# A change to a kernel

A Trainium2 kernel in Tile. Each change is traced through the code before it is run; then its result is given, and at the end why.

## The inputs

From the reference program:

~~~python
kernel_name = 'mk_flamingo_gated_d2_seqx_r8_fbb3c4'
~~~

The reference program's inputs, by name, type and shape:

~~~text
x: float32 [16, 128, 256]
ctx_2048: float32 [16, 128, 256]
g_xattn: float32 [2]
g_ffn: float32 [2]
L0_ffn_W_syn: float32 [1024, 256]
L0_ffn_b_syn: float32 [1024]
L0_ffn_W_out: float32 [256, 1024]
L0_ffn_b_out: float32 [256]
L0_ffn_gamma: float32 [256]
L0_ffn_beta: float32 [256]
L1_xattn_ssm_kernel: float32 [16, 256]
L1_xattn_D: float32 [16]
L1_ffn_gate_w: float32 [64, 256]
L1_ffn_w_gate_up: float32 [64, 352, 256]
L1_ffn_w_down: float32 [64, 256, 176]
L1_ffn_ws_gate_up: float32 [704, 256]
L1_ffn_ws_down: float32 [256, 352]
~~~

## The kernel

This version passes the check below. Parts that the changes do not touch are left out, as marked.

~~~python
from contextlib import ExitStack
import concourse.bass as bass
import concourse.tile as tile
from concourse import mybir
from concourse.masks import make_identity
from concourse._compat import with_exitstack
FP = mybir.dt.float32
AF = mybir.ActivationFunctionType
ALU = mybir.AluOpType
AX = mybir.AxisListType
PSUM = bass.MemoryType.PSUM
DRAM = bass.MemoryType.DRAM
P = 128
B, S, D = 16, 128, 256
GB = 4
NG = B // GB
GT = GB * S
NC = D // P
N_SYN = 1024
NSC = N_SYN // P
TOP_SYN = max(1, int(N_SYN * (1.0 - 0.9)))
H, HD = 16, 8
E, TOP_K, FFN = 64, 6, 176
SHARED = 2 * FFN
ROUTED_CH = E * FFN // P
MOE_CH = ROUTED_CH + -(-SHARED // P)
W_COLS = 3 * D
EPS = 1e-5
ROUND = 12582912.0
LOWEST = -3.0e38
def bcast(ap, axis, n):
    out = ap.unsqueeze(axis)
# ... lines 33 to 40 stand in the diff
    cx: bass.AP,
    g_xattn: bass.AP,
    g_ffn: bass.AP,
    w_syn_t: bass.AP,
    b_syn: bass.AP,
    w_out_t: bass.AP,
    b_out: bass.AP,
    gamma: bass.AP,
    beta: bass.AP,
    conv_pad: bass.AP,
    conv_d: bass.AP,
    gate_t: bass.AP,
    moe_w: bass.AP,
    out: bass.AP,
):
    nc = tc.nc
    const = ctx.enter_context(tc.tile_pool(name="const", bufs=1))
    grp = ctx.enter_context(tc.tile_pool(name="grp", bufs=2))
    one = ctx.enter_context(tc.tile_pool(name="one", bufs=1))
    work = ctx.enter_context(tc.tile_pool(name="work", bufs=2))
    small = ctx.enter_context(tc.tile_pool(name="small", bufs=4))
    wts = ctx.enter_context(tc.tile_pool(name="wts", bufs=4))
    moe = ctx.enter_context(tc.tile_pool(name="moe", bufs=3))
    dram = ctx.enter_context(tc.tile_pool(name="dram", bufs=2, space=DRAM))
    ps_a = ctx.enter_context(tc.tile_pool(name="ps_a", bufs=2, space=PSUM))
    ps_m = ctx.enter_context(tc.tile_pool(name="ps_m", bufs=2, space=PSUM))
    ps_o = ctx.enter_context(tc.tile_pool(name="ps_o", bufs=1, space=PSUM))
    def psum(name):
        return ps_a.tile([P, 512], FP, tag="ps", name=name)
    def load_group(g):
        xs = one.tile([P, GB, D], FP, tag="xs", name=f"xs_{g}")
        cs = one.tile([P, GB, D], FP, tag="cs", name=f"cs_{g}")
        b0 = g * GB
        nc.sync.dma_start(xs, x[b0 : b0 + GB].rearrange("b s d -> s b d"))
        nc.sync.dma_start(cs, cx[b0 : b0 + GB].rearrange("b s d -> s b d"))
        return xs, cs
    first = load_group(0)
    ident = const.tile([P, P], FP, name="ident")
    make_identity(nc, ident)
    flip = const.tile([P, P], FP, name="flip")
    nc.gpsimd.memset(flip, 0.0)
    nc.gpsimd.affine_select(
        out=flip,
        in_=flip,
        compare_op=ALU.not_equal,
        fill=1.0,
        base=-(P - 1),
        pattern=[[1, P]],
        channel_multiplier=1,
    )
    ones = const.tile([P, P], FP, name="ones")
    nc.vector.memset(ones, 1.0)
    eps = const.tile([P, 1], FP, name="eps")
    nc.vector.memset(eps, EPS)
    gates = const.tile([P, 4], FP, name="gates")
    nc.sync.dma_start(gates[:, 0:2], g_xattn.partition_broadcast(P))
    nc.sync.dma_start(gates[:, 2:4], g_ffn.partition_broadcast(P))
    tg = const.tile([P, 4], FP, name="tg")
    nc.scalar.activation(tg, gates, AF.Tanh)
    tg_attn0, tg_attn1 = tg[:, 0:1], tg[:, 1:2]
    tg_ffn0, tg_ffn1 = tg[:, 2:3], tg[:, 3:4]
    ws = const.tile([P, NC, N_SYN], FP, name="ws")
    wo = const.tile([P, NSC, D], FP, name="wo")
    bs_b = const.tile([P, N_SYN], FP, name="bs_b")
    bo_b = const.tile([P, D], FP, name="bo_b")
    gam_b = const.tile([P, D], FP, name="gam_b")
    bet_b = const.tile([P, D], FP, name="bet_b")
    gate_w = const.tile([P, NC, E], FP, name="gate_w")
    toe = const.tile([P, H, 2, P], FP, name="toe")
    cd_b = const.tile([P, H], FP, name="cd_b")
    raw = one.tile([P, 2 * NC * N_SYN + H * 2 * P], FP, tag="kv", name="raw")
    n_w = NC * N_SYN
    ws_raw = raw[:, :n_w].rearrange("p (c n) -> p c n", c=NC)
    wo_raw = raw[:, n_w : 2 * n_w].rearrange("p (c d) -> p c d", c=NSC)
    hankel = raw[:, 2 * n_w :].rearrange("p (h c) -> p h c", h=H)
# ... lines 116 to 131 left out
    sums = const.tile([P, 2], FP, name="sums")
    for i, w_raw in enumerate((ws_raw, wo_raw)):
# ... lines 134 to 136 left out
    tot = psum("tot")
    nc.tensor.matmul(tot[:, :2], ones, sums, start=True, stop=True)
    scale = const.tile([P, 2], FP, name="scale")
    nc.vector.tensor_scalar_mul(scale, tot[:, :2], 1.0 / (N_SYN * D))
    inv = const.tile([P, 2], FP, name="inv")
    nc.vector.tensor_scalar_add(inv, scale, 1e-8)
    nc.vector.reciprocal(inv, inv)
    for i, (w_raw, q, eng) in enumerate(
        ((ws_raw, ws, nc.vector), (wo_raw, wo, nc.gpsimd))
    ):
# ... lines 147 to 153 left out
    for h0 in range(0, H, 2):
        pt = psum(f"pt_{h0}")
# ... lines 156 to 169 left out
    def norm_scales(src, tag):
        st = small.tile([P, GB, 6], FP, tag="st", name=f"st_{tag}")
        mv = small.tile([P, GB, 2], FP, tag="mv", name=f"mv_{tag}")
        for j in range(GB):
            nc.vector.bn_stats(st[:, j, :], src[:, j, :])
        for j in range(GB):
            nc.vector.bn_aggr(mv[:, j, :], st[:, j, :])
        rs = small.tile([P, GB], FP, tag="rs", name=f"rs_{tag}")
        nc.scalar.activation(rs, mv[:, :, 1], AF.Sqrt, bias=eps)
        nc.vector.reciprocal(rs, rs)
        return mv, rs
    def layernorm(src, tag):
        mv, rs = norm_scales(src, tag)
        y = work.tile([P, GB, D], FP, tag="ln", name=f"ln_{tag}")
        for j in range(GB):
            nc.vector.tensor_scalar(
                y[:, j, :], src[:, j, :], mv[:, j, 0:1], rs[:, j : j + 1],
                ALU.subtract, ALU.mult,
            )
        return y
    def transposed(src, name):
        pt = psum(name)
        for c in range(NC):
            nc.tensor.transpose(
                pt[:, c * P : (c + 1) * P], src[:, c * P : (c + 1) * P], ident
            )
        return pt[:, : NC * P].rearrange("p (c t) -> p c t", c=NC)
    def before_moe(g, loaded, result):
        xs, cs = loaded
        ctx_t = one.tile([P, NC, GB, S], FP, tag="ctx_t", name=f"ctx_t_{g}")
        q1 = layernorm(xs, f"q_{g}")
        x1 = one.tile([P, GB, D], FP, tag="x1", name=f"x1_{g}")
# ... lines 202 to 214 left out
            nmax = small.tile([P, NC], FP, tag="nmax", name=f"nmax_{g}_{j}")
            nc.vector.tensor_reduce(nmax, psc, AX.X, ALU.max)
            nc.vector.tensor_scalar_mul(nmax, nmax, -(D**-0.5))
            ex = work.tile([P, NC, D], FP, tag="ex", name=f"ex_{g}_{j}")
            den = small.tile([P, NC], FP, tag="den", name=f"den_{g}_{j}")
# ... lines 220 to 229 left out
            vt = work.tile([P, NC, S], FP, tag="vt", name=f"vt_{g}_{j}")
# ... lines 231 to 242 left out
        h1 = layernorm(x1, f"h_{g}")
        yield
        yn = one.tile([P, GB, D], FP, tag="yn", name=f"yn_{g}")
        for j in range(GB):
            pt = transposed(h1[:, j, :], f"pht_{g}_{j}")
            h1t = work.tile([P, NC, S], FP, tag="h1t", name=f"h1t_{g}_{j}")
# ... lines 249 to 263 left out
            hb = work.tile([P, D], FP, tag="hb", name=f"hb_{g}_{j}")
            nc.gpsimd.tensor_tensor(hb, h1[:, j, :], bo_b, ALU.add)
            yield
            rest = work.tile([P, N_SYN], FP, tag="rest", name=f"rest_{g}_{j}")
            src, left = z, TOP_SYN
            while True:
                m8 = small.tile([P, 8], FP, tag="m8", name=f"m8_{g}_{j}_{left}")
# ... lines 271 to 276 left out
            thr = small.tile([P, 1], FP, tag="thr", name=f"thr_{g}_{j}")
            nc.vector.tensor_scalar_max(thr, m8[:, left - 1 : left], 0.0)
            hid = work.tile([P, N_SYN], FP, tag="rest", name=f"hid_{g}_{j}")
            nc.vector.scalar_tensor_tensor(hid, z, thr, z, ALU.is_ge, ALU.mult)
            hid_t = work.tile([P, NSC, P], FP, tag="hid_t", name=f"hid_t_{g}_{j}")
# ... lines 282 to 300 left out
        x2 = x1
# ... lines 302 to 306 left out
        q3 = layernorm(x2, f"q3_{g}")
        q3t = one.tile([P, NC, GB, S], FP, tag="q3t", name=f"q3t_{g}")
# ... lines 309 to 312 left out
        kv = one.tile([P, NC, H, GB, HD * HD], FP, tag="kv", name=f"kv_{g}")
# ... lines 314 to 323 left out
        o3t = one.tile([P, NC, GB, S], FP, tag="yn", name=f"o3t_{g}")
# ... lines 325 to 331 left out
            pr = work.tile([P, NC * GB, HD, HD], FP, tag="pr", name=f"pr_{g}_{h}")
# ... lines 333 to 346 left out
        x3 = grp.tile([P, GB, D], FP, tag="x3", name=f"x3_{g}")
# ... lines 348 to 355 left out
        h4 = layernorm(x3, f"h4_{g}")
        h4t = grp.tile([P, NC, GT], FP, tag="h4t", name=f"h4t_{g}")
# ... lines 358 to 368 left out
            nm = small.tile([P, 1], FP, tag="nm", name=f"nm_{g}_{j}")
            nc.vector.tensor_reduce(nm, pl[:, :E], AX.X, ALU.max, negate=True)
            sc2 = work.tile([P, E + 2], FP, tag="sc", name=f"sc_{g}_{j}")
            nc.gpsimd.memset(sc2[:, E:], -2.0)
            sc = sc2[:, :E]
            sd = small.tile([P, 1], FP, tag="sd", name=f"sd_{g}_{j}")
# ... lines 375 to 377 left out
            t8 = small.tile([P, 8], FP, tag="t8", name=f"t8_{g}_{j}")
            nc.vector.max(t8, sc)
            tsum = small.tile([P, 1], FP, tag="tsum", name=f"tsum_{g}_{j}")
# ... lines 381 to 384 left out
            mk = work.tile([P, E + 2], FP, tag="mk", name=f"mk_{g}_{j}")
# ... lines 386 to 396 left out
    def experts(g, x3, h4t, comb_d):
        acc = [ps_o.tile([P, GT], FP, tag=f"acc{c}", name=f"acc{c}_{g}") for c in range(NC)]
        def down(ch, w, act):
            for c in range(NC):
                nc.tensor.matmul(
                    acc[c],
                    w[:, 2 * D + c * P : 2 * D + (c + 1) * P],
                    act,
                    start=(ch == 0),
                    stop=(ch == MOE_CH - 1),
                )
        last = None
        for ch in range(MOE_CH):
# ... lines 410 to 412 left out
            if routed:
                cw = wts.tile([P, GT], FP, tag="cw", name=f"cw_{g}_{ch}")
                f = ch * P
                while f < (ch + 1) * P:
                    e = f // FFN
                    n = min((e + 1) * FFN, (ch + 1) * P) - f
                    r = f - ch * P
                    nc.sync.dma_start(
                        cw[r : r + n, :], comb_d[e : e + 1, :].to_broadcast([n, GT])
                    )
                    f += n
            pg = ps_m.tile([P, GT], FP, tag="pg", name=f"pg_{g}_{ch}")
            pu = ps_m.tile([P, GT], FP, tag="pu", name=f"pu_{g}_{ch}")
            for k, pd in enumerate((pg, pu)):
                for c in range(NC):
                    at = k * D + c * P
                    nc.tensor.matmul(
                        pd,
                        w[:, at : at + P],
                        h4t[:, c, :],
                        start=(c == 0),
                        stop=(c == NC - 1),
                    )
            act = moe.tile([P, GT], FP, tag="act", name=f"act_{g}_{ch}")
            sg = moe.tile([P, GT], FP, tag="sg", name=f"sg_{g}_{ch}")
            nc.scalar.activation(sg, pg, AF.Silu)
            if routed:
                nc.gpsimd.tensor_tensor(sg, sg, cw, ALU.mult)
            nc.vector.tensor_tensor(act, pu, sg, ALU.mult)
            if last is not None:
                down(*last)
            last = (ch, w, act)
            yield
        down(*last)
        acc_s = one.tile([P, NC, GT], FP, tag="acc_s", name=f"acc_s_{g}")
        nc.scalar.copy(acc_s[:, 0, :], acc[0])
        nc.vector.tensor_copy(acc_s[:, 1, :], acc[1])
        res = one.tile([P, GB, D], FP, tag="res", name=f"res_{g}")
        for j in range(GB):
            pt = psum(f"pres_{g}_{j}")
            for c in range(NC):
                nc.tensor.transpose(
                    pt[:, c * P : (c + 1) * P], acc_s[:, c, j * S : (j + 1) * S], ident
                )
            nc.vector.scalar_tensor_tensor(
                res[:, j, :], pt[:, :D], tg_ffn1, x3[:, j, :], ALU.mult, ALU.add
            )
        nc.sync.dma_start(
            out[g * GB : (g + 1) * GB].rearrange("b s d -> s b d"), res
        )
        yield
    result = {}
    for _ in before_moe(0, first, result):
        pass
    for g in range(NG):
        ahead = iter(())
        if g + 1 < NG:
            ahead = before_moe(g + 1, load_group(g + 1), result)
        for _ in experts(g, *result.pop(g)):
            next(ahead, None)
# ... lines 473 to 478 stand in the diff
              L1_ffn_w_gate_up, L1_ffn_w_down, L1_ffn_ws_gate_up, L1_ffn_ws_down):
    import numpy as np
    pad = MOE_CH * P - E * FFN - SHARED
    def hidden_units(routed, shared):
        rows = np.concatenate([routed.reshape(-1, D), shared, np.zeros((pad, D), routed.dtype)])
        return rows.reshape(MOE_CH, P, D)
    w1, s1 = np.asarray(L1_ffn_w_gate_up), np.asarray(L1_ffn_ws_gate_up)
    w2, s2 = np.asarray(L1_ffn_w_down), np.asarray(L1_ffn_ws_down)
    parts = []
    for rows in (hidden_units(w1[:, :FFN], s1[:SHARED]), hidden_units(w1[:, FFN:], s1[SHARED:])):
        parts.append(rows.reshape(MOE_CH, P, NC, P).transpose(0, 3, 2, 1).reshape(MOE_CH, P, D))
    parts.append(hidden_units(w2.transpose(0, 2, 1), s2.T))
    kernel_rows = np.asarray(L1_xattn_ssm_kernel)
    return {
        "x": x,
        "cx": ctx_2048,
        "g_xattn": g_xattn,
        "g_ffn": g_ffn,
        "w_syn_t": np.asarray(L0_ffn_W_syn).T,
        "b_syn": L0_ffn_b_syn,
        "w_out_t": np.asarray(L0_ffn_W_out).T,
        "b_out": L0_ffn_b_out,
        "gamma": L0_ffn_gamma,
        "beta": L0_ffn_beta,
        "conv_pad": np.pad(kernel_rows, ((0, 0), (P - 1, 1))),
        "conv_d": L1_xattn_D,
        "gate_t": np.asarray(L1_ffn_gate_w).T,
        "moe_w": np.concatenate(parts, axis=2),
    }
def kernel(**inputs):
    import numpy as _np
    import concourse.bacc as _bacc
    import concourse.tile as _tile
    from concourse import mybir as _mybir
    from concourse.bass_utils import run_bass_kernel_spmd as _run
    nc = _bacc.Bacc("TRN2", target_bir_lowering=False, num_devices=1)
    arrays, args = {}, []
    for name, a in _laid_out(**inputs).items():
        a = _np.ascontiguousarray(a)
        arrays[f"in_{name}_dram"] = a
        args.append(nc.dram_tensor(f"in_{name}_dram", a.shape, _mybir.dt.from_np(a.dtype), kind="ExternalInput").ap())
    for i, (shape, dtype) in enumerate(_OUTS):
        dt = _mybir.dt.from_np(_np.dtype(dtype))
        args.append(nc.dram_tensor(f"out_{i}_dram", shape, dt, kind="ExternalOutput").ap())
    with _tile.TileContext(nc) as tc:
        flamingo_gated_kernel(tc, *args)
    r = _run(nc, [arrays], core_ids=[0])
    got = tuple(r.results[0][f"out_{i}_dram"] for i in range(len(_OUTS)))
    return got[0]
~~~

## The check

Each version is built for the chip and then run in the instruction-level simulator with its race detector on. The run must end, and the outputs must be finite and agree with the reference within bounds. A version can fail by a data race, a semaphore race, a deadlock, NaN or inf, wrong values, a read of memory that it has not written, or a refusal by the build. The simulator fills memory that was never written with NaN and refuses most reads of bytes that still belong to an earlier tile. Tile gives a tile its slot at its first write; tiles of one tag take their slots in the order in which the code first writes them, while other ready work may be reordered; a deadlock over slots is found when the kernel is built.

## Change 1, to the kernel above

~~~diff
--- before.py
+++ after.py
@@ -33,8 +33,20 @@
     shape = list(out.shape)
     shape[axis] = n
     return out.to_broadcast(shape)
+CAP = 256
+SEG = 384
+OVER = 4
+ROW = D + E + 1
+DUMP = B * S
+ALL = B * S + P
+NT = B * S // P
+FA = 112
+FB = FFN - FA
+SYNC = mybir.DependencyInfo(mybir.DependencyClass.Sync, mybir.DependencyReason.DATA)
+I32 = mybir.dt.int32
+GU = 4 * FFN
 @with_exitstack
-def flamingo_gated_kernel(
+def general_path(
     ctx: ExitStack,
     tc: tile.TileContext,
     x: bass.AP,
@@ -473,6 +485,761 @@
             next(ahead, None)
         for _ in ahead:
             pass
+@with_exitstack
+def flamingo_gated_kernel(ctx: ExitStack, tc: tile.TileContext, *args):
+    flag = fast_path(tc, *args)
+    with tc.If(flag != 0):
+        general_path(tc, *args)
+@with_exitstack
+def fast_path(
+    ctx: ExitStack,
+    tc: tile.TileContext,
+    x: bass.AP,
+    cx: bass.AP,
+    g_xattn: bass.AP,
+    g_ffn: bass.AP,
+    w_syn_t: bass.AP,
+    b_syn: bass.AP,
+    w_out_t: bass.AP,
+    b_out: bass.AP,
+    gamma: bass.AP,
+    beta: bass.AP,
+    conv_pad: bass.AP,
+    conv_d: bass.AP,
+    gate_t: bass.AP,
+    moe_w: bass.AP,
+    out: bass.AP,
+):
+    nc = tc.nc
+    dram = ctx.enter_context(tc.tile_pool(name="f_dram", bufs=1, space=DRAM))
+    keep = ctx.enter_context(tc.tile_pool(name="f_keep", bufs=1))
+    wts = ctx.enter_context(tc.tile_pool(name="f_wts", bufs=4))
+    slots_d = dram.tile([(E + 1) * SEG, ROW], FP, name="slots_d")
+    acc_d = [dram.tile([ALL, D], FP, name=f"acc{k}_d") for k in range(2)]
+    flag_d = dram.tile([1, 1], I32, name="flag_d")
+    ident = keep.tile([P, P], FP, name="ident")
+    make_identity(nc, ident)
+    blank = keep.tile([P, ROW], FP, name="blank")
+    nc.gpsimd.memset(blank, 0.0)
+    nc.gpsimd.iota(
+        blank[:, D + E :].bitcast(I32), pattern=[[0, 1]], base=DUMP, channel_multiplier=1
+    )
+    n_fill = (E + 1) * SEG // P
+    slots_by_tile = slots_d.rearrange("(t p) r -> p t r", p=P)
+    fill_ins = []
+    for t0 in range(0, n_fill, 65):
+        n = min(65, n_fill - t0)
+        fill_ins.append(
+            nc.scalar.dma_start(
+                slots_by_tile[:, t0 : t0 + n, :], bcast(blank, 1, n)
+            )
+        )
+    nc.scalar.dma_start(
+        acc_d[1].rearrange("(t p) d -> p t d", p=P), bcast(blank[:, :D], 1, ALL // P)
+    )
+    nc.scalar.dma_start(acc_d[0][DUMP:, :], blank[:, :D])
+    by_expert = []
+    for e in range(E):
+        we = dram.tile([P, GU], FP, name=f"we_{e}")
+        by_expert.append(we)
+        for f0, n_f in ((0, FA), (FA, FB)):
+            done = 0
+            while done < n_f:
+                ch, r = divmod(e * FFN + f0 + done, P)
+                n = min(P - r, n_f - done)
+                src = moe_w[ch, :, : 2 * D].rearrange("p (k c u) -> p k c u", k=2, c=NC)
+                if f0 == 0:
+                    to = we[:, : 4 * FA].rearrange("p (k u) -> p k u", k=4)
+                    nc.sync.dma_start(
+                        to[:, :, done : done + n],
+                        src.rearrange("p k c u -> p (k c) u")[:, :, r : r + n],
+                    )
+                else:
+                    to = we[:, 4 * FA :].rearrange("p (c k u) -> p c k u", c=NC, k=2)
+                    for c in range(NC):
+                        nc.sync.dma_start(
+                            to[:, c, :, done : done + n], src[:, :, c, r : r + n]
+                        )
+                done += n
+    scatters = []
+    marks = keep.tile([P, E], FP, name="marks")
+    first_slot = keep.tile([P, E], FP, name="first_slot")
+    nc.gpsimd.iota(
+        first_slot, pattern=[[SEG, E]], base=1, channel_multiplier=0,
+        allow_small_or_imprecise_dtypes=True,
+    )
+    ones = keep.tile([P, P], FP, name="ones")
+    nc.vector.memset(ones, 1.0)
+    with ExitStack() as front:
+        pool = lambda name, bufs, **k: front.enter_context(
+            tc.tile_pool(name=name, bufs=bufs, **k)
+        )
+        const = pool("f_const", 1)
+        grp = pool("f_grp", 2)
+        one = pool("f_one", 1)
+        work = pool("f_work", 2)
+        small = pool("f_small", 4)
+        rows_p = pool("f_rows", 6)
+        ps_a = pool("f_ps", 4, space=PSUM)
+        ps_m = pool("f_psm", 2, space=PSUM)
+        def psum(name):
+            return ps_a.tile([P, 512], FP, tag="ps", name=name)
+        def load_group(g):
+            xs = grp.tile([P, GB, D], FP, tag="xs", name=f"xs_{g}")
+            cs = grp.tile([P, GB, D], FP, tag="cs", name=f"cs_{g}")
+            b0 = g * GB
+            nc.sync.dma_start(xs, x[b0 : b0 + GB].rearrange("b s d -> s b d"))
+            nc.sync.dma_start(cs, cx[b0 : b0 + GB].rearrange("b s d -> s b d"))
+            return xs, cs
+        first = load_group(0)
+        flip = const.tile([P, P], FP, name="flip")
+        nc.gpsimd.memset(flip, 0.0)
+        nc.gpsimd.affine_select(
+            out=flip,
+            in_=flip,
+            compare_op=ALU.not_equal,
+            fill=1.0,
+            base=-(P - 1),
+            pattern=[[1, P]],
+            channel_multiplier=1,
+        )
+        before = const.tile([P, P], FP, name="before")
+        nc.gpsimd.affine_select(
+            out=before,
+            in_=ones,
+            compare_op=ALU.is_gt,
+            fill=0.0,
+            base=0,
+            pattern=[[1, P]],
+            channel_multiplier=-1,
+        )
+        nc.gpsimd.affine_select(
+            out=marks,
+            in_=first_slot,
+            compare_op=ALU.is_equal,
+            fill=0.0,
+            base=0,
+            pattern=[[0, E]],
+            channel_multiplier=1,
+        )
+        eps = const.tile([P, 1], FP, name="eps")
+        nc.vector.memset(eps, EPS)
+        gates = const.tile([P, 4], FP, name="gates")
+        nc.sync.dma_start(gates[:, 0:2], g_xattn.partition_broadcast(P))
+        nc.sync.dma_start(gates[:, 2:4], g_ffn.partition_broadcast(P))
+        tg = const.tile([P, 4], FP, name="tg")
+        nc.scalar.activation(tg, gates, AF.Tanh)
+        tg_attn0, tg_attn1 = tg[:, 0:1], tg[:, 1:2]
+        tg_ffn0, tg_ffn1 = tg[:, 2:3], tg[:, 3:4]
+        ws = const.tile([P, NC, N_SYN], FP, name="ws")
+        wo = const.tile([P, NSC, D], FP, name="wo")
+        bs_b = const.tile([P, N_SYN], FP, name="bs_b")
+        bo_b = const.tile([P, D], FP, name="bo_b")
+        gam_b = const.tile([P, D], FP, name="gam_b")
+        bet_b = const.tile([P, D], FP, name="bet_b")
+        gate_w = const.tile([P, NC, E], FP, name="gate_w")
+        toe = const.tile([P, H, 2, P], FP, name="toe")
+        cd_b = const.tile([P, H], FP, name="cd_b")
+        n_sh = MOE_CH - ROUTED_CH
+        shw = const.tile([P, n_sh, W_COLS], FP, name="shw")
+        setup = tc.tile_pool(name="f_setup", bufs=1)
+        with setup as once:
+            raw = once.tile([P, 2 * NC * N_SYN + H * 2 * P], FP, name="raw")
+            n_w = NC * N_SYN
+            ws_raw = raw[:, :n_w].rearrange("p (c n) -> p c n", c=NC)
+            wo_raw = raw[:, n_w : 2 * n_w].rearrange("p (c d) -> p c d", c=NSC)
+            hankel = raw[:, 2 * n_w :].rearrange("p (h c) -> p h c", h=H)
+            nc.sync.dma_start(ws_raw, w_syn_t.rearrange("(c p) n -> p c n", p=P))
+            nc.sync.dma_start(wo_raw, w_out_t.rearrange("(c p) d -> p c d", p=P))
+            nc.sync.dma_start(bs_b, b_syn.partition_broadcast(P))
+            nc.sync.dma_start(bo_b, b_out.partition_broadcast(P))
+            nc.sync.dma_start(gam_b, gamma.partition_broadcast(P))
+            nc.sync.dma_start(bet_b, beta.partition_broadcast(P))
+            nc.sync.dma_start(gate_w, gate_t.rearrange("(c p) e -> p c e", p=P))
+            nc.sync.dma_start(cd_b, conv_d.partition_broadcast(P))
+            nc.sync.dma_start(
+                hankel,
+                bass.AP(
+                    tensor=conv_pad.tensor,
+                    offset=0,
+                    ap=[[1, P], [conv_pad.shape[1], H], [1, 2 * P]],
+                ),
+            )
+            nc.sync.dma_start(shw, moe_w[ROUTED_CH:].rearrange("c p w -> p c w"))
+            sums = const.tile([P, 2], FP, name="sums")
+            for i, w_raw in enumerate((ws_raw, wo_raw)):
+                nc.vector.tensor_reduce(
+                    sums[:, i : i + 1], w_raw, AX.XY, ALU.add, apply_absolute_value=True
+                )
+            tot = psum("tot")
+            nc.tensor.matmul(tot[:, :2], ones, sums, start=True, stop=True)
+            scale = const.tile([P, 2], FP, name="scale")
+            nc.vector.tensor_scalar_mul(scale, tot[:, :2], 1.0 / (N_SYN * D))
+            inv = const.tile([P, 2], FP, name="inv")
+            nc.vector.tensor_scalar_add(inv, scale, 1e-8)
+            nc.vector.reciprocal(inv, inv)
+            for i, (w_raw, q, eng) in enumerate(
+                ((ws_raw, ws, nc.vector), (wo_raw, wo, nc.gpsimd))
+            ):
+                eng.tensor_scalar(q, w_raw, inv[:, i : i + 1], 1.0, ALU.mult, ALU.min)
+                eng.tensor_scalar(q, q, -1.0, ROUND, ALU.max, ALU.add)
+                eng.tensor_scalar(q, q, ROUND, scale[:, i : i + 1], ALU.subtract, ALU.mult)
+                eng.tensor_tensor(q, q, w_raw, ALU.subtract)
+                eng.tensor_tensor(q, q, w_raw, ALU.add)
+            nc.vector.tensor_scalar_mul(gam_b, gam_b, tg_ffn0)
+            nc.vector.tensor_scalar_mul(bet_b, bet_b, tg_ffn0)
+            for h0 in range(0, H, 2):
+                pt = psum(f"pt_{h0}")
+                nc.tensor.matmul(
+                    pt,
+                    flip,
+                    hankel[:, h0 : h0 + 2, :].rearrange("p h c -> p (h c)"),
+                    start=True,
+                    stop=True,
+                )
+                nc.scalar.copy(toe[:, h0 : h0 + 2].rearrange("p h k l -> p (h k l)"), pt)
+            for h in range(H):
+                nc.vector.scalar_tensor_tensor(
+                    toe[:, h, 0, :], ident, cd_b[:, h : h + 1], toe[:, h, 0, :],
+                    ALU.mult, ALU.add,
+                )
+        kv_p = pool("f_kv", 2)
+        def norm_scales(src, tag):
+            st = small.tile([P, GB, 6], FP, tag="st", name=f"st_{tag}")
+            mv = small.tile([P, GB, 2], FP, tag="mv", name=f"mv_{tag}")
+            for j in range(GB):
+                nc.vector.bn_stats(st[:, j, :], src[:, j, :])
+            for j in range(GB):
+                nc.vector.bn_aggr(mv[:, j, :], st[:, j, :])
+            rs = small.tile([P, GB], FP, tag="rs", name=f"rs_{tag}")
+            nc.scalar.activation(rs, mv[:, :, 1], AF.Sqrt, bias=eps)
+            nc.vector.reciprocal(rs, rs)
+            return mv, rs
+        def layernorm(src, tag):
+            mv, rs = norm_scales(src, tag)
+            y = work.tile([P, GB, D], FP, tag="ln", name=f"ln_{tag}")
+            for j in range(GB):
+                nc.vector.tensor_scalar(
+                    y[:, j, :], src[:, j, :], mv[:, j, 0:1], rs[:, j : j + 1],
+                    ALU.subtract, ALU.mult,
+                )
+            return y
+        def transposed(src, name):
+            pt = psum(name)
+            for c in range(NC):
+                nc.tensor.transpose(
+                    pt[:, c * P : (c + 1) * P], src[:, c * P : (c + 1) * P], ident
+                )
+            return pt[:, : NC * P].rearrange("p (c t) -> p c t", c=NC)
+        def group(g, loaded):
+            xs, cs = loaded
+            ctx_t = grp.tile([P, NC, GB, S], FP, tag="ctx_t", name=f"ctx_t_{g}")
+            q1 = layernorm(xs, f"q_{g}")
+            x1 = grp.tile([P, GB, D], FP, tag="x1", name=f"x1_{g}")
+            yield
+            for j in range(GB):
+                pt = transposed(cs[:, j, :], f"pct_{g}_{j}")
+                nc.scalar.copy(ctx_t[:, :, j, :], pt)
+                psc = psum(f"psc_{g}_{j}").rearrange("p (c d) -> p c d", c=NC)
+                for c in range(NC):
+                    nc.tensor.matmul(
+                        psc[:, c, :],
+                        cs[:, j, c * P : (c + 1) * P],
+                        q1[:, j, :],
+                        start=True,
+                        stop=True,
+                    )
+                nmax = small.tile([P, NC], FP, tag="nmax", name=f"nmax_{g}_{j}")
+                nc.vector.tensor_reduce(nmax, psc, AX.X, ALU.max)
+                nc.vector.tensor_scalar_mul(nmax, nmax, -(D**-0.5))
+                ex = work.tile([P, NC, D], FP, tag="ex", name=f"ex_{g}_{j}")
+                den = small.tile([P, NC], FP, tag="den", name=f"den_{g}_{j}")
+                for c in range(NC):
+                    nc.scalar.activation(
+                        ex[:, c, :],
+                        psc[:, c, :],
+                        AF.Exp,
+                        bias=nmax[:, c : c + 1],
+                        scale=D**-0.5,
+                        accum_out=den[:, c : c + 1],
+                    )
+                nc.vector.reciprocal(den, den)
+                vt = work.tile([P, NC, S], FP, tag="vt", name=f"vt_{g}_{j}")
+                nc.vector.tensor_tensor(vt, ctx_t[:, :, j, :], bcast(den, 2, S), ALU.mult)
+                po = psum(f"pao_{g}_{j}")
+                for c in range(NC):
+                    nc.tensor.matmul(
+                        po[:, :D], vt[:, c, :], ex[:, c, :],
+                        start=(c == 0), stop=(c == NC - 1),
+                    )
+                nc.vector.scalar_tensor_tensor(
+                    x1[:, j, :], po[:, :D], tg_attn0, xs[:, j, :], ALU.mult, ALU.add
+                )
+                yield
+            h1 = layernorm(x1, f"h_{g}")
+            yield
+            yn = one.tile([P, GB, D], FP, tag="yn", name=f"yn_{g}")
+            for j in range(GB):
+                pt = transposed(h1[:, j, :], f"pht_{g}_{j}")
+                h1t = work.tile([P, NC, S], FP, tag="h1t", name=f"h1t_{g}_{j}")
+                nc.scalar.copy(h1t, pt)
+                z = work.tile([P, N_SYN], FP, tag="z", name=f"z_{g}_{j}")
+                for n0 in range(0, N_SYN, 512):
+                    pz = psum(f"pz_{g}_{j}_{n0}")
+                    for c in range(NC):
+                        nc.tensor.matmul(
+                            pz,
+                            h1t[:, c, :],
+                            ws[:, c, n0 : n0 + 512],
+                            start=(c == 0),
+                            stop=(c == NC - 1),
+                        )
+                    nc.vector.tensor_tensor(
+                        z[:, n0 : n0 + 512], pz, bs_b[:, n0 : n0 + 512], ALU.add
+                    )
+                hb = work.tile([P, D], FP, tag="hb", name=f"hb_{g}_{j}")
+                nc.gpsimd.tensor_tensor(hb, h1[:, j, :], bo_b, ALU.add)
+                yield
+                rest = work.tile([P, N_SYN], FP, tag="rest", name=f"rest_{g}_{j}")
+                src, left = z, TOP_SYN
+                while True:
+                    m8 = small.tile([P, 8], FP, tag="m8", name=f"m8_{g}_{j}_{left}")
+                    nc.vector.max(m8, src)
+                    if left <= 8:
+                        break
+                    nc.vector.match_replace(rest, m8, src, LOWEST)
+                    src, left = rest, left - 8
+                    yield
+                thr = small.tile([P, 1], FP, tag="thr", name=f"thr_{g}_{j}")
+                nc.vector.tensor_scalar_max(thr, m8[:, left - 1 : left], 0.0)
+                hid = work.tile([P, N_SYN], FP, tag="rest", name=f"hid_{g}_{j}")
+                nc.vector.scalar_tensor_tensor(hid, z, thr, z, ALU.is_ge, ALU.mult)
+                hid_t = one.tile([P, NSC, P], FP, tag="hid_t", name=f"hid_t_{g}_{j}")
+                for k0 in range(0, NSC, 4):
+                    pt = psum(f"phd_{g}_{j}_{k0}")
+                    for k in range(4):
+                        nc.tensor.transpose(
+                            pt[:, k * P : (k + 1) * P],
+                            hid[:, (k0 + k) * P : (k0 + k + 1) * P],
+                            ident,
+                        )
+                    nc.scalar.copy(
+                        hid_t[:, k0 : k0 + 4, :].rearrange("p k t -> p (k t)"), pt
+                    )
+                po = psum(f"pfo_{g}_{j}")
+                for k in range(NSC):
+                    nc.tensor.matmul(
+                        po[:, :D], hid_t[:, k, :], wo[:, k, :],
+                        start=(k == 0), stop=(k == NSC - 1),
+                    )
+                nc.vector.tensor_tensor(yn[:, j, :], po[:, :D], hb, ALU.add)
+                yield
+            y = layernorm(yn, f"y_{g}")
+            x2 = x1
+            for j in range(GB):
+                nc.gpsimd.tensor_tensor(x2[:, j, :], x1[:, j, :], bet_b, ALU.add)
+                nc.gpsimd.tensor_tensor(y[:, j, :], y[:, j, :], gam_b, ALU.mult)
+                nc.gpsimd.tensor_tensor(x2[:, j, :], x2[:, j, :], y[:, j, :], ALU.add)
+            yield
+            q3 = layernorm(x2, f"q3_{g}")
+            q3t = one.tile([P, NC, GB, S], FP, tag="q3t", name=f"q3t_{g}")
+            for j in range(GB):
+                pt = transposed(q3[:, j, :], f"pqt_{g}_{j}")
+                nc.scalar.copy(q3t[:, :, j, :], pt)
+            yield
+            o3t = one.tile([P, NC, GB, S], FP, tag="yn", name=f"o3t_{g}")
+            for h0 in range(0, H, 4):
+                kv = kv_p.tile([P, NC, 4, GB, HD * HD], FP, tag="kv", name=f"kv_{g}_{h0}")
+                for c in range(NC):
+                    for j in range(GB):
+                        heads = ctx_t[:, c, j, h0 * HD : (h0 + 4) * HD].rearrange(
+                            "p (h i) -> p h i", h=4
+                        )
+                        nc.gpsimd.tensor_tensor(
+                            kv[:, c, :, j, :].rearrange("p h (i k) -> p h i k", i=HD),
+                            bcast(heads, 3, HD),
+                            bcast(heads, 2, HD),
+                            ALU.mult,
+                        )
+                yield
+                for h in range(h0, h0 + 4):
+                    py = psum(f"py_{g}_{h}")
+                    kvs = [kv[:, c, h - h0].rearrange("p b k -> p (b k)") for c in range(NC)]
+                    half = GB * HD * HD
+                    nc.tensor.matmul(
+                        py[:, :half], toe[:, h, 0, :], kvs[0], start=True, stop=True
+                    )
+                    nc.tensor.matmul(
+                        py[:, half:], toe[:, h, 1, :], kvs[0], start=True, stop=False
+                    )
+                    nc.tensor.matmul(
+                        py[:, half:], toe[:, h, 0, :], kvs[1], start=False, stop=True
+                    )
+                    pr = work.tile([P, NC * GB, HD, HD], FP, tag="pr", name=f"pr_{g}_{h}")
+                    qh = q3t[:, :, :, h * HD : (h + 1) * HD].rearrange(
+                        "p c b i -> p (c b) i"
+                    )
+                    nc.vector.tensor_tensor(
+                        pr,
+                        py.rearrange("p (r i k) -> p r i k", i=HD, k=HD),
+                        bcast(qh, 3, HD),
+                        ALU.mult,
+                    )
+                    nc.vector.tensor_reduce(
+                        o3t[:, :, :, h * HD : (h + 1) * HD].rearrange(
+                            "p c b k -> p (c b) k"
+                        ),
+                        pr.rearrange("p r i k -> p r k i"),
+                        AX.X,
+                        ALU.add,
+                    )
+                    yield
+            x3 = grp.tile([P, GB, D], FP, tag="xs", name=f"x3_{g}")
+            for j in range(GB):
+                pt = psum(f"pot_{g}_{j}")
+                for c in range(NC):
+                    nc.tensor.transpose(pt[:, c * P : (c + 1) * P], o3t[:, c, j, :], ident)
+                nc.vector.scalar_tensor_tensor(
+                    x3[:, j, :], pt[:, :D], tg_attn1, x2[:, j, :], ALU.mult, ALU.add
+                )
+            yield
+            mv4, rs4 = norm_scales(x3, f"h4_{g}")
+            h4t = one.tile([P, NC, GT], FP, tag="h4t", name=f"h4t_{g}")
+            for j in range(GB):
+                cols = slice(j * S, (j + 1) * S)
+                row = rows_p.tile([P, ROW], FP, tag="row", name=f"row_{g}_{j}")
+                h4 = row[:, :D]
+                nc.vector.tensor_scalar(
+                    h4, x3[:, j, :], mv4[:, j, 0:1], rs4[:, j : j + 1],
+                    ALU.subtract, ALU.mult,
+                )
+                nc.gpsimd.iota(
+                    row[:, D + E :].bitcast(I32),
+                    pattern=[[0, 1]],
+                    base=(g * GB + j) * P,
+                    channel_multiplier=1,
+                )
+                pt = transposed(h4, f"p4t_{g}_{j}")
+                nc.scalar.copy(h4t[:, :, cols], pt)
+                pl = psum(f"pl_{g}_{j}")
+                for c in range(NC):
+                    nc.tensor.matmul(
+                        pl[:, :E], h4t[:, c, cols], gate_w[:, c, :],
+                        start=(c == 0), stop=(c == NC - 1),
+                    )
+                nm = small.tile([P, 1], FP, tag="nm", name=f"nm_{g}_{j}")
+                nc.vector.tensor_reduce(nm, pl[:, :E], AX.X, ALU.max, negate=True)
+                sc2 = work.tile([P, E + 2], FP, tag="sc", name=f"sc_{g}_{j}")
+                nc.gpsimd.memset(sc2[:, E:], -2.0)
+                sc = sc2[:, :E]
+                sd = small.tile([P, 1], FP, tag="sd", name=f"sd_{g}_{j}")
+                nc.scalar.activation(sc, pl[:, :E], AF.Exp, bias=nm, accum_out=sd)
+                nc.vector.reciprocal(sd, sd)
+                nc.vector.tensor_scalar_mul(sc, sc, sd)
+                t8 = small.tile([P, 8], FP, tag="t8", name=f"t8_{g}_{j}")
+                nc.vector.max(t8, sc)
+                tsum = small.tile([P, 1], FP, tag="tsum", name=f"tsum_{g}_{j}")
+                nc.vector.tensor_reduce(tsum, t8[:, :TOP_K], AX.X, ALU.add)
+                nc.vector.tensor_scalar_add(tsum, tsum, 1e-20)
+                nc.vector.reciprocal(tsum, tsum)
+                nc.vector.memset(t8[:, TOP_K:], -2.0)
+                mk = work.tile([P, E + 2], FP, tag="mk", name=f"mk_{g}_{j}")
+                nc.vector.match_replace(mk, t8, sc2, -1.0)
+                chosen = work.tile([P, E], FP, tag="chosen", name=f"chosen_{g}_{j}")
+                nc.vector.tensor_scalar(chosen, mk[:, :E], 0.0, None, ALU.is_lt)
+                nc.vector.tensor_scalar_mul(tsum, tsum, tg_ffn1)
+                nc.vector.scalar_tensor_tensor(
+                    row[:, D : D + E], sc, tsum, chosen, ALU.mult, ALU.mult
+                )
+                pp = psum(f"pp_{g}_{j}")
+                nc.tensor.matmul(pp[:, :E], before, chosen, start=True, stop=False)
+                nc.tensor.matmul(pp[:, :E], ones, marks, start=False, stop=True)
+                taken = work.tile([P, E], FP, tag="taken", name=f"taken_{g}_{j}")
+                nc.vector.tensor_tensor(taken, pp[:, :E], chosen, ALU.mult)
+                nc.vector.tensor_tensor(marks, marks, chosen, ALU.add)
+                s8 = small.tile([P, 8], FP, tag="s8", name=f"s8_{g}_{j}")
+                nc.vector.max(s8, taken)
+                at = rows_p.tile([P, 8], I32, tag="at", name=f"at_{g}_{j}")
+                nc.vector.tensor_scalar_add(at, s8, -1.0)
+                for k in range(TOP_K):
+                    put = nc.gpsimd.indirect_dma_start(
+                        out=slots_d,
+                        out_offset=bass.IndirectOffsetOnAxis(ap=at[:, k : k + 1], axis=0),
+                        in_=row,
+                        in_offset=None,
+                        bounds_check=(E + 1) * SEG - 1,
+                        oob_is_err=False,
+                    )
+                    tc.declare_no_dep(put.ins, group="slots", reason="each row once")
+                    tc.add_to_no_dep_group("slots", put.ins)
+                    for fill in fill_ins:
+                        tc.add_manual_dep(put.ins, fill.ins.name, SYNC, reason="filled before")
+                    scatters.append(put)
+                yield
+            acts = []
+            for ch in range(n_sh):
+                pg = ps_m.tile([P, GT], FP, tag="pg", name=f"spg_{g}_{ch}")
+                pu = ps_m.tile([P, GT], FP, tag="pu", name=f"spu_{g}_{ch}")
+                for k, pd in enumerate((pg, pu)):
+                    for c in range(NC):
+                        nc.tensor.matmul(
+                            pd,
+                            shw[:, ch, k * D + c * P : k * D + (c + 1) * P],
+                            h4t[:, c, :],
+                            start=(c == 0),
+                            stop=(c == NC - 1),
+                        )
+                act = one.tile([P, GT], FP, tag=f"sact{ch}", name=f"sact_{g}_{ch}")
+                nc.scalar.activation(act, pg, AF.Silu)
+                nc.vector.tensor_tensor(act, pu, act, ALU.mult)
+                acts.append(act)
+            yield
+            for j in range(GB):
+                po = psum(f"pso_{g}_{j}")
+                for ch in range(n_sh):
+                    nc.tensor.matmul(
+                        po[:, :D],
+                        acts[ch][:, j * S : (j + 1) * S],
+                        shw[:, ch, 2 * D :],
+                        start=(ch == 0),
+                        stop=(ch == n_sh - 1),
+                    )
+                nc.vector.scalar_tensor_tensor(
+                    x3[:, j, :], po[:, :D], tg_ffn1, x3[:, j, :], ALU.mult, ALU.add
+                )
+            nc.sync.dma_start(
+                acc_d[0][g * GT : (g + 1) * GT, :].rearrange("(b s) d -> s b d", s=S), x3
+            )
+            yield
+        running, started, turn = [group(0, first)], 1, 0
+        while running:
+            for r in list(running):
+                if next(r, "end") == "end":
+                    running.remove(r)
+            turn += 1
+            if started < NG and len(running) < 2 and turn >= 32 * started:
+                running.append(group(started, load_group(started)))
+                started += 1
+    moe = ctx.enter_context(tc.tile_pool(name="f_moe", bufs=3))
+    ov = ctx.enter_context(tc.tile_pool(name="f_ov", bufs=1))
+    ps_x = ctx.enter_context(tc.tile_pool(name="f_psx", bufs=2, space=PSUM))
+    ps_g = ctx.enter_context(tc.tile_pool(name="f_psg", bufs=2, space=PSUM))
+    pn = ps_x.tile([P, 512], FP, tag="pt", name="pn")
+    nc.tensor.matmul(pn[:, :E], ones, marks, start=True, stop=True)
+    count = ov.tile([P, E], FP, name="count")
+    nc.vector.tensor_tensor(count, pn[:, :E], first_slot, ALU.subtract)
+    nc.vector.tensor_scalar_add(count, count, 1.0)
+    top = ov.tile([P, 1], FP, name="top")
+    nc.vector.tensor_reduce(top, count, AX.X, ALU.max)
+    number = ov.tile([P, E], FP, name="number")
+    nc.gpsimd.iota(
+        number, pattern=[[1, E]], base=0, channel_multiplier=0,
+        allow_small_or_imprecise_dtypes=True,
+    )
+    down_from = ov.tile([P, E], FP, name="down_from")
+    nc.vector.tensor_scalar(down_from, number, -1.0, float(E), ALU.mult, ALU.add)
+    over = ov.tile([P, E], FP, name="over")
+    nc.vector.scalar_tensor_tensor(over, count, float(CAP), down_from, ALU.is_gt, ALU.mult)
+    o8 = ov.tile([P, 8], FP, name="o8")
+    nc.vector.max(o8, over)
+    bad = ov.tile([P, 2], FP, name="bad")
+    nc.vector.tensor_scalar(bad[:, 0:1], top, float(SEG), None, ALU.is_gt)
+    nc.vector.tensor_scalar(bad[:, 1:2], o8[:, OVER : OVER + 1], 0.0, None, ALU.is_gt)
+    bad_i = ov.tile([P, 1], I32, name="bad_i")
+    nc.vector.tensor_tensor(bad_i, bad[:, 0:1], bad[:, 1:2], ALU.max)
+    nc.sync.dma_start(flag_d, bad_i[0:1, :])
+    who = ov.tile([P, OVER], FP, name="who")
+    nc.vector.tensor_scalar(who, o8[:, :OVER], -1.0, float(E), ALU.mult, ALU.add)
+    part = ov.tile([P, 1], FP, name="part")
+    nc.gpsimd.iota(
+        part, pattern=[[0, 1]], base=0, channel_multiplier=1,
+        allow_small_or_imprecise_dtypes=True,
+    )
+    over_row = ov.tile([P, OVER], I32, name="over_row")
+    f_row = ov.tile([P, OVER], FP, name="f_row")
+    nc.vector.tensor_scalar(f_row, who, float(SEG), float(CAP), ALU.mult, ALU.add)
+    nc.vector.tensor_scalar(over_row, f_row, part, None, ALU.add)
+    chunk = ov.tile([P, OVER], FP, name="chunk")
+    nc.vector.tensor_scalar(chunk, who, FFN / P, 0.4375, ALU.mult, ALU.subtract)
+    nc.vector.tensor_scalar(chunk, chunk, ROUND, ROUND, ALU.add, ALU.subtract)
+    unit = ov.tile([P, OVER, 3], FP, name="unit")
+    for i in range(3):
+        nc.vector.tensor_scalar(
+            unit[:, :, i], chunk, float(P), float(i * P), ALU.mult, ALU.add
+        )
+    nc.vector.tensor_scalar(unit, unit, part, None, ALU.add)
+    w_row = ov.tile([P, OVER * 3], I32, name="w_row")
+    nc.vector.tensor_copy(w_row, unit.rearrange("p j i -> p (j i)"))
+    f_first = ov.tile([P, OVER], FP, name="f_first")
+    nc.vector.tensor_scalar_mul(f_first, who, float(FFN))
+    nc.vector.tensor_tensor(unit, unit, bcast(f_first, 2, 3), ALU.subtract)
+    own = ov.tile([P, OVER, 3], FP, name="own")
+    nc.vector.tensor_scalar(own, unit, 0.0, None, ALU.is_ge)
+    nc.vector.scalar_tensor_tensor(own, unit, float(FFN), own, ALU.is_lt, ALU.mult)
+    moe_rows = moe_w.rearrange("c p w -> (c p) w")
+    n_added = [0]
+    def add_rows(y, where):
+        k = n_added[0] % 2
+        n_added[0] += 1
+        nc.gpsimd.indirect_dma_start(
+            out=acc_d[k],
+            out_offset=bass.IndirectOffsetOnAxis(ap=where, axis=0),
+            in_=y,
+            in_offset=None,
+            bounds_check=ALL - 1,
+            oob_is_err=True,
+            compute_op=ALU.add,
+        )
+    def load_weights(e):
+        gu = wts.tile([P, GU], FP, tag="gu", name=f"gu_{e}")
+        wa = wts.tile([FA, D], FP, tag="wa", name=f"wa_{e}")
+        wb = wts.tile([FB, D], FP, tag="wb", name=f"wb_{e}")
+        rows = moe_rows[e * FFN : (e + 1) * FFN, 2 * D :]
+        nc.sync.dma_start(gu, by_expert[e])
+        nc.sync.dma_start(wa, rows[:FA])
+        nc.sync.dma_start(wb, rows[FA:])
+        return gu, wa, wb
+    def load_slots(e):
+        xt = moe.tile([P, 2, ROW], FP, tag="xt", name=f"xt_{e}")
+        got = nc.sync.dma_start(
+            xt, slots_d[e * SEG : e * SEG + CAP, :].rearrange("(t p) r -> p t r", p=P)
+        )
+        if e < 2:
+            for put in scatters:
+                tc.add_manual_dep(got.ins, put.ins.name, SYNC, reason="rows before")
+        return xt
+    def expert(e, xt, gu, wa, wb):
+        pt = ps_x.tile([P, NC, 2, P], FP, tag="pt", name=f"pxt_{e}")
+        for c in range(NC):
+            for t in range(2):
+                nc.tensor.transpose(pt[:, c, t, :], xt[:, t, c * P : (c + 1) * P], ident)
+        xe = moe.tile([P, NC, CAP], FP, tag="xe", name=f"xe_{e}")
+        nc.vector.tensor_copy(xe, pt.rearrange("p c t s -> p c (t s)"))
+        pg = ps_g.tile([P, 2, CAP], FP, tag="pg", name=f"epg_{e}")
+        for k in range(2):
+            for c in range(NC):
+                nc.tensor.matmul(
+                    pg[:FA, k, :],
+                    gu[:, (k * NC + c) * FA : (k * NC + c + 1) * FA],
+                    xe[:, c, :],
+                    start=(c == 0),
+                    stop=(c == NC - 1),
+                )
+        pq = ps_g.tile([P, CAP], FP, tag="pq", name=f"epq_{e}")
+        for c in range(NC):
+            nc.tensor.matmul(
+                pq,
+                gu[:, 4 * FA + c * P : 4 * FA + (c + 1) * P],
+                xe[:, c, :],
+                start=(c == 0),
+                stop=(c == NC - 1),
+            )
+        sa = moe.tile([FA, CAP], FP, tag="sa", name=f"sa_{e}")
+        sb = moe.tile([FB, CAP], FP, tag="sb", name=f"sb_{e}")
+        nc.scalar.activation(sa, pg[:FA, 0, :], AF.Silu)
+        nc.scalar.activation(sb, pq[:FB, :], AF.Silu)
+        nc.vector.tensor_tensor(sa, pg[:FA, 1, :], sa, ALU.mult)
+        nc.vector.tensor_tensor(sb, pq[FB:, :], sb, ALU.mult)
+        def down():
+            py = ps_x.tile([P, 2, D], FP, tag="py", name=f"epy_{e}")
+            ys = moe.tile([P, 2, D], FP, tag="ys", name=f"ys_{e}")
+            for t in range(2):
+                at = slice(t * P, (t + 1) * P)
+                nc.tensor.matmul(py[:, t, :], sa[:, at], wa, start=True, stop=False)
+                nc.tensor.matmul(py[:, t, :], sb[:, at], wb, start=False, stop=True)
+                nc.scalar.activation(
+                    ys[:, t, :], py[:, t, :], AF.Copy, scale=xt[:, t, D + e : D + e + 1]
+                )
+            for t in range(2):
+                add_rows(ys[:, t, :], xt[:, t, D + E :].bitcast(I32))
+        return down
+    def gathered(name, shape, tag, src, where, after=()):
+        got = ov.tile(shape, FP, tag=tag, name=name)
+        ins = nc.gpsimd.indirect_dma_start(
+            out=got,
+            out_offset=None,
+            in_=src,
+            in_offset=bass.IndirectOffsetOnAxis(ap=where, axis=0),
+            bounds_check=src.shape[0] - 1,
+            oob_is_err=False,
+        )
+        for put in after:
+            tc.add_manual_dep(ins.ins, put.ins.name, SYNC, reason="rows before")
+        return got
+    def overflow_load(j):
+        xo = gathered(f"xo_{j}", [P, ROW], f"xo{j}", slots_d, over_row[:, j : j + 1], scatters)
+        wo3 = [
+            gathered(
+                f"wo_{j}_{i}", [P, W_COLS], f"wo{i}", moe_rows, w_row[:, 3 * j + i : 3 * j + i + 1]
+            )
+            for i in range(3)
+        ]
+        return xo, wo3
+    def overflow(j, xo, wo3):
+        pick = ov.tile([P, E], FP, tag="pick", name=f"pick_{j}")
+        wj = ov.tile([P, 1], FP, tag="wj", name=f"wj_{j}")
+        nc.vector.scalar_tensor_tensor(
+            pick, number, who[:, j : j + 1], xo[:, D : D + E], ALU.is_equal, ALU.mult,
+            accum_out=wj,
+        )
+        pt = ps_x.tile([P, 512], FP, tag="pt", name=f"oxt_{j}")
+        for c in range(NC):
+            nc.tensor.transpose(pt[:, c * P : (c + 1) * P], xo[:, c * P : (c + 1) * P], ident)
+        xe = moe.tile([P, NC, P], FP, tag="xe", name=f"oxe_{j}")
+        nc.vector.tensor_copy(xe, pt[:, : NC * P].rearrange("p (c t) -> p c t", c=NC))
+        acts = []
+        for i in range(3):
+            pg = ps_g.tile([P, 2, P], FP, tag="pg", name=f"opg_{j}_{i}")
+            for k in range(2):
+                for c in range(NC):
+                    at = k * D + c * P
+                    nc.tensor.matmul(
+                        pg[:, k, :], wo3[i][:, at : at + P], xe[:, c, :],
+                        start=(c == 0), stop=(c == NC - 1),
+                    )
+            act = ov.tile([P, P], FP, tag=f"oact{i}", name=f"oact_{j}_{i}")
+            nc.scalar.activation(act, pg[:, 0, :], AF.Silu)
+            nc.vector.scalar_tensor_tensor(
+                act, pg[:, 1, :], own[:, j, i : i + 1], act, ALU.mult, ALU.mult
+            )
+            acts.append(act)
+        py = ps_x.tile([P, 2, D], FP, tag="py", name=f"opy_{j}")
+        for i in range(3):
+            nc.tensor.matmul(
+                py[:, 0, :], acts[i], wo3[i][:, 2 * D :], start=(i == 0), stop=(i == 2)
+            )
+        ys = moe.tile([P, 2, D], FP, tag="ys", name=f"oys_{j}")
+        nc.scalar.activation(ys[:, 0, :], py[:, 0, :], AF.Copy, scale=wj)
+        add_rows(ys[:, 0, :], xo[:, D + E :].bitcast(I32))
+    weights, slots = {}, {}
+    for e in range(2):
+        weights[e], slots[e] = load_weights(e), load_slots(e)
+    last = None
+    waiting = {}
+    for e in range(E):
+        if e + 2 < E:
+            weights[e + 2], slots[e + 2] = load_weights(e + 2), load_slots(e + 2)
+        todo = expert(e, slots.pop(e), *weights.pop(e))
+        if last is not None:
+            last()
+        last = todo
+        j, r = divmod(e - 40, 4)
+        if 0 <= j < OVER and r == 0:
+            waiting[j] = overflow_load(j)
+        if 0 <= j < OVER and r == 2:
+            overflow(j, *waiting.pop(j))
+    last()
+    for t0 in range(0, NT, 4):
+        a = [
+            moe.tile([P, 4, D], FP, tag=f"fin{k}", name=f"fin{k}_{t0}") for k in range(2)
+        ]
+        for k in range(2):
+            nc.sync.dma_start(
+                a[k], acc_d[k][t0 * P : (t0 + 4) * P, :].rearrange("(t p) d -> p t d", p=P)
+            )
+        nc.vector.tensor_tensor(a[0], a[0], a[1], ALU.add)
+        nc.sync.dma_start(out[t0 : t0 + 4].rearrange("b s d -> s b d"), a[0])
+    return nc.values_load(flag_d, min_val=0, max_val=1)
 _OUTS = [((16, 128, 256), 'float32')]
 def _laid_out(x, ctx_2048, g_xattn, g_ffn, L0_ffn_W_syn, L0_ffn_b_syn, L0_ffn_W_out, L0_ffn_b_out,
               L0_ffn_gamma, L0_ffn_beta, L1_xattn_ssm_kernel, L1_xattn_D, L1_ffn_gate_w,
~~~

### Trace

1. The hunks in order.
- Hunk 1 adds the constants CAP=256, SEG=384, OVER=4, ROW=321, FA=112, FB=64, and renames the old kernel `general_path`.
- Hunk 2 adds a new entry: `fast_path`, then `tc.If(flag != 0)` around `general_path`.
- `fast_path` start: DRAM tiles `slots_d`, `acc_d`, `flag_d`, `we_{e}`, plus fills and weight repacking.
- Front: pools f_const, f_grp(2), f_one(1), f_work(2), f_small(4), f_rows(6), f_ps(4), f_psm(2), f_setup and f_kv(2). A `group` generator is run with up to two groups interleaved.
- Routing: `marks`, slot numbers, scatters outside ordinary dependencies, manual edges.
- Back: pools f_moe, f_ov, f_psx, f_psg; 64 experts, overflow, accumulating scatters, final sum, flag load.

2. Fills. `n_fill` = 65*384/128 = 195, so trips t0 = 0, 65, 130 of 65 tiles each cover `slots_d` fully. Blank column 320 holds 2048+p, so a 128-row tile of blank slots names 128 different dump rows, the last being 2175 = ALL-1. `acc_d[1]` is zeroed whole, `acc_d[0][DUMP:]` is zeroed, and `acc_d[0]` rows 0 to 2047 come from `x3`. Nothing is read unwritten here.

3. Slot numbers. `marks` starts with 1+384e on partition 0 only. `pp` = earlier tokens in the tile + ones^T marks, so the first token of expert e gets 1+384e, and `at` subtracts 1. Six positive entries come first in `s8`, and only k<6 is used. Indices are unique across scatters. Does an accumulating DMA repeat an index? Per expert the tokens differ, and dump rows differ by partition; the Trainium skill (DMA: Bandwidth & Descriptors) demands uniqueness within one DMA, and it holds.

4. Are loads of `slots_d` for e >= 2 ordered behind the scatters, given `if e < 2`? All `xt` tiles share tag "xt", so xt_2 is first written after xt_0 and xt_1. All are issued from sync, which has by then waited for every scatter before xt_0. The gathers carry `after=scatters`. Closed.

5. PSUM. Front: f_ps 4 banks + pg, pu x 2 = 8. Back: pt, py x 2 + pg, pq x 2 = 8, each at most 512 fp32. In `pg` the k=0 group ends before k=1 starts in the same bank, so the cleared bits harm nothing. `pq[FB:, :]` starts at partition 64 in PSUM with `sb` in SBUF at 0; only one SBUF tensor input exists, so the two-quadrant rule does not apply. Legal.

6. SBUF at the front, bytes per partition.
- keep: 512+1312+256+256+512 = 2848.
- wts: 4*(2816+1024+1024) = 19456.
- const: 50944.
- grp: 2*16384 = 32768.
- one: yn, hid_t, q3t, h4t 16384 + sact 6144 = 22528.
- work: 2*20544 = 41088.
- small: 4*448 = 1792.
- rows: 6*1344 = 8064.
- raw: 32768 (kv, 16384, comes after it).

The sum is 212256 against about 212,800 (about 208 KiB). It fits, by about 550.

7. Interleaving. Steps of one `group`: step 1 q1; 2-5 attention; 6 h1. TOP_SYN = 102, so 12 replacements per j: j=0 takes steps 7-20, j=1 21-34, j=2 35-48, j=3 49-62. Step 63 is `y`/x2, 64 q3, 65 kv, 66-69 heads 0-3, 70 kv, 71-74 heads 4-7, 75 kv, 76-79, 80 kv, 81-84 heads 12-15, 85 x3. `turn >= 32 * started` starts group 1 after turn 32, so its step s runs in turn 32+s. Group 0 goes first in each turn.

8. Do shared single-buffer tags survive that? `yn = one.tile(... tag="yn")` and `o3t = one.tile(... tag="yn")` share one slot (f_one has bufs=1). First writes in code order: yn_0 at turn 20, yn_1 at turn 52 (group 1 step 20, `nc.vector.tensor_tensor(yn[:, j, :], po[:, :D], hb, ALU.add)`), o3t_0 at turn 66. The order is yn_0, yn_1, o3t_0.

9. First hand-over: yn_1 waits until `layernorm(yn, ...)` of group 0 at turn 63. Until then pfo_1_0 and hb_1_0 are held. Group 0 needs hb_0_3 (takes hb_0_2's buffer), hid_0_3 (takes rest_0_3's, last read earlier in that turn), and ps tiles with three slots still free. y_0 is reached, yn_0 is released and yn_1 gets the slot. No cycle here.

10. Second hand-over: o3t_0 needs yn_1 released, which needs `layernorm(yn, "y_1")` at group 1 step 63, turn 95, hence yn_1[:,2] (turn 80) and yn_1[:,3] (turn 94). Can group 1 get there while o3t_0 is blocked? Other ready work may move ahead, but tag order stays.
- pr_0_0 and pr_0_1 (tag pr, bufs 2) are written at turns 66 and 67; their only readers are the `tensor_reduce` calls into o3t_0, which are blocked. pr_0_2 has no slot.
- py_0_2 (68), py_0_3 (69), py_0_4 (71) and py_0_5 (72) are then read by nobody. Tag "ps" has 4 slots, and those four tiles can fill them all.
- Next in tag "ps" comes py_0_6 (73), and further on up to py_0_11 (79); group 1's earlier psum tiles end with pz_1_2 at turn 67. phd_1_2_0 at turn 80 comes behind these.

11. Does any release break this? py_0_2 needs pr_0_2, which needs pr_0_0 released, which needs the reduce into o3t_0, which needs the yn slot, which needs y_1, which needs pfo_1_2 and so phd_1_2_0, which needs py_0_6 and followers to be written, which needs py_0_2's bank. The chain returns to its start. The kv buffers do not intervene: kv_0_0 and kv_0_4 fit the two slots. The cycle does not depend on timing, since every edge is a slot edge in code order or a data edge.

12. Other places, briefly. `xs`/x3 with 2 slots: xs_0, xs_1, x3_0, xs_2; xs_0 is released by attention, so no cycle. `ln`: h_0 and h_1 hold the two, y_0 takes h_0's, q3_0 takes y_0's; clear. Whether `we_{e}` tiles without a tag each get their own buffer is left open; they are named apart, and the verdict does not rest on it.

13. Weighing: the arithmetic, indices and scatter ordering close. The single "yn" slot shared by two interleaved groups, with yn_1 ordered ahead of o3t_0, forms a cycle through pr and ps that would be met while the kernel is scheduled. The forecast is a deadlock over slots.

Verdict before the run: it deadlocks (chance of passing: 10 in 100).

### Result

The version deadlocked.

~~~text
DeadlockException: Deadlock detected!
Tile sc_0_2_1804 (needed by I-1805, InstMemset from kernel.py::933) is waiting for a slot of tag 'sc' of pool 'f_work' (bufs=2); all of that tag's slots are held by sc_0_0_1680, sc_0_1_1742.
Tile gu_4_4656 (needed by I-4659, InstDMACopy from kernel.py::1098) is waiting for a slot of tag 'gu' of pool 'f_wts' (bufs=4); all of that tag's slots are held by gu_0_4568, gu_1_4576, gu_2_4584, gu_3_4613.
Tile wa_4_4657 (needed by I-4660, InstDMACopy from kernel.py::1099) is waiting for a slot of tag 'wa' of pool 'f_wts' (bufs=4); all of that tag's slots are held by wa_0_4569, wa_1_4577, wa_2_4585, wa_3_4614.
Tile wb_4_4658 (needed by I-4661, InstDMACopy from kernel.py::1100) is waiting for a slot of tag 'wb' of pool 'f_wts' (bufs=4); all of that tag's slots are held by wb_0_4570, wb_1_4578, wb_2_4586, wb_3_4615.
Tile o3t_0_1345 (needed by I-1364, InstTensorReduce from kernel.py::888) is waiting for a slot of tag 'yn' of pool 'f_one' (bufs=1); all of that tag's slots are held by yn_1_1012.
Tile pr_0_2_1421 (needed by I-1422, InstTensorTensor from kernel.py::882) is waiting for a slot of tag 'pr' of pool 'f_work' (bufs=2); all of that tag's slots are held by pr_0_0_1362, pr_0_1_1398.
Tile kv_0_12_1542 (needed by I-1543, InstTensorTensor from kernel.py::858) is waiting for a slot of tag 'kv' of pool 'f_kv' (bufs=2); all of that tag's slots are held by kv_0_4_1438, kv_0_8_1490.
Tile py_0_6_1470 (needed by I-1471, InstMatmult from kernel.py::869) is waiting for a slot of tag 'ps' of pool 'f_ps' (bufs=4); all of that tag's slots are held by py_0_2_1417, py_0_3_1428, py_0_4_1450, py_0_5_1460.
If the tiles on a line above must be live at the same time, raise bufs= for their tag or give some of them another tag.
  line 1290, in kernel: with _tile.TileContext(nc) as tc:
~~~

## Trying a fix

Steps 10 and 11 already found this: `yn_1` holds the one slot of tag 'yn' that `o3t_0` waits for. `pr_0_0` and `pr_0_1` then hold 'pr', and `py_0_2` to `py_0_5` hold 'ps' ahead of `py_0_6`. The 'sc', 'kv' and weight lines follow from that.

~~~diff
--- before.py
+++ after.py
@@ -779,5 +779,5 @@
             h1 = layernorm(x1, f"h_{g}")
             yield
-            yn = one.tile([P, GB, D], FP, tag="yn", name=f"yn_{g}")
+            yn = grp.tile([P, GB, D], FP, tag="cs", name=f"yn_{g}")
             for j in range(GB):
                 pt = transposed(h1[:, j, :], f"pht_{g}_{j}")
@@ -848,5 +848,5 @@
                 nc.scalar.copy(q3t[:, :, j, :], pt)
             yield
-            o3t = one.tile([P, NC, GB, S], FP, tag="yn", name=f"o3t_{g}")
+            o3t = grp.tile([P, NC, GB, S], FP, tag="cs", name=f"o3t_{g}")
             for h0 in range(0, H, 4):
                 kv = kv_p.tile([P, NC, 4, GB, HD * HD], FP, tag="kv", name=f"kv_{g}_{h0}")
~~~

Within a group `cs`, `yn` and `o3t` live one after another, in steps 1-5, 20-63 and 66-85. At most two groups run, so the two 'cs' slots suffice in code order. All three tiles take 4096 bytes, and the front shrinks by 4096. The other front tags also fit their counts. The main risk is a fault in values, ordering or the build of the back part, which the deadlock kept from running. Chance of passing: 66 in 100.

The patched version passed the check.

The run confirms that the build, simulation and race check now end well; the patched version was not run on a chip. The patch cures the fault for the check and keeps the interleaving. It gives up some prefetch room: a later `cs` load may now wait for an earlier group's `yn` or `o3t`. Raising the 32 in `turn >= 32 * started` until groups no longer overlap would also mend it, at the cost of the interleaving.

## Why change 1 failed

The rule, a slot at first write with the order in one tag kept as the code writes it, is stated with the check. A tile that finds no free slot in its tag waits, and the wait is harmless while the holder can be released without the waiting tile, as when `yn_1` waits for `yn_0` in step 9. It is a deadlock when the holder's release needs the waiting tile, as when `o3t_0` waits for `yn_1`. The kernel before the change shared its tag safely with one slot, because only one `before_moe` generator ran at a time.

On a chip. The build stops while the instructions are being ordered, so no program exists and nothing reaches a chip.

The trace in hindsight. The forecast was right. Step 10 decided it, with step 8 giving the slot order, and step 11 closed the cycle. Recounting gives the same turns (52, 66, 80, 95) and the same 212256 bytes in step 6. Step 12 left open whether each `we_{e}` tile has its own buffer, and the verdict did not rest on it. Step 12 named no second fault, and the patched version passed without one showing. Step 3 says too much where it calls the indices unique for any input: they are so only while no expert takes more than `SEG` = 384 tokens. The next row would fall into the segment of the following expert, and `bad[:, 0:1]` then sets the flag under which `general_path` computes the output again.

To carry over. When a change interleaves generators that ran one at a time before, list the first writes of every shared tag with few slots in the new order. Then follow each held tile's release through the other tags, PSUM tags included, to see whether it needs the tile that waits.
